# A change to a kernel

A Trainium2 kernel in raw Bass. Each change is traced through the code before it is run; then its result is given, and at the end why.

## The inputs

From the reference program:

~~~python
kernel_name = 'mk_gnn_ffn_d1_gnn_r8_4cca5f'
~~~

The reference program's inputs, by name, type and shape:

~~~text
x: float32 [6250, 256]
src: int32 [100000]
dst: int32 [100000]
edge_weight: float32 [100000]
L0_gnn_weight: float32 [32, 256]
L0_gnn_gamma: float32 [256]
L0_gnn_beta: float32 [256]
L0_ffn_W_gat: float32 [256, 16]
L0_ffn_att_src: float32 [4, 4]
L0_ffn_att_dst: float32 [4, 4]
L0_ffn_b_gat: float32 [16]
L0_ffn_ln_gamma: float32 [16]
L0_ffn_ln_beta: float32 [16]
L0_ffn_W1: float32 [4, 256, 512]
L0_ffn_b1: float32 [4, 512]
L0_ffn_W2: float32 [4, 512, 256]
L0_ffn_b2: float32 [4, 256]
L0_ffn_edge_index: int32 [2, 131072]
~~~

## The kernel

This version passes the check below. Parts that the changes do not touch are left out, as marked.

~~~python
import concourse.bass as bass
import concourse.mybir as mybir
from contextlib import ExitStack, contextmanager
P = 128
IDX = [[0, 1, 2, 3, 4, 5, 6, 7], [1, 0, 3, 2, 5, 4, 7, 6], [2, 3, 0, 1, 6, 7, 4, 5], [3, 2, 1, 0, 7, 6, 5, 4],
       [4, 5, 6, 7, 0, 1, 2, 3], [5, 4, 7, 6, 1, 0, 3, 2], [6, 7, 4, 5, 2, 3, 0, 1], [7, 6, 5, 4, 3, 2, 1, 0]]
SIGN = [[1, 1, 1, 1, 1, 1, 1, 1], [1, -1, 1, -1, 1, -1, -1, 1], [1, -1, -1, 1, 1, 1, -1, -1],
        [1, 1, -1, -1, 1, -1, 1, -1], [1, -1, -1, -1, -1, 1, 1, 1], [1, 1, -1, 1, -1, -1, -1, 1],
        [1, 1, 1, -1, -1, 1, -1, -1], [1, -1, 1, 1, -1, -1, 1, -1]]
BIG = 1e30
EPS = 1e-5
class Chain:
    def __init__(self, eng, sem):
        self.eng, self.sem, self.base, self.n, self.turn = eng, sem, 0, 0, None
    def value(self):
        return self.base + self.n if self.turn is None else self.turn + (self.base + self.n)
    def __call__(self, ins):
        self.mark(ins)
        self.wait()
    def mark(self, ins):
        ins.then_inc(self.sem, 1)
        self.n += 1
    def wait(self):
        self.eng.wait_ge(self.sem, self.value())
    @contextmanager
    def loop(self, first, end, per):
        self.base, self.n = self.base + self.n - first * per, 0
        with self.eng.Fori(first, end) as i:
            self.turn = i * per
            yield i
            assert self.n == per, (self.n, per)
        self.base, self.n, self.turn = self.base + end * per, 0, None
def gnn_moe(nc, x, src, dst, edge_weight, gnn_w, gnn_gamma, gnn_beta, w_gat, att_src, att_dst, b_gat,
            ln_gamma, ln_beta, w1, b1, w2, b2, edge_index, out):
    f32, bf16, i32, u32 = mybir.dt.float32, mybir.dt.bfloat16, mybir.dt.int32, mybir.dt.uint32
    ALU, ACT, AX = mybir.AluOpType, mybir.ActivationFunctionType, mybir.AxisListType
    N, D = x.shape
    NT = -(-N // P)
    NP = NT * P
    LAST = N - (NT - 1) * P
    E1 = src.shape[0]
    FULL = E1 // P
    REST = E1 - FULL * P
    ROWB = -(-(FULL + 1 + NT + 1) // P)
    STEPS = FULL + 1 + NT
    HS = 13
    TURNS = 32
    assert TURNS * 2 * HS >= STEPS and (TURNS + 1) * 2 * HS <= ROWB * P
    WW = 4
    assert (NT - 1) % WW == 0
    E2 = edge_index.shape[1]
    RUN = E2 // P
    GT = 4
    HT = 16
    RT = RUN // (2 * HT)
    assert RT == TURNS and RUN % (2 * HT) == 0
    CH = 2 * HT
    NE, FF = w1.shape[0], w1.shape[2]
    H = w_gat.shape[1] // NE
    HE = H * NE
    KD = D // P
    MF = FF // P
    TB = 2 * P
    FT = NP // TB
    assert FT * TB + P == NP and FT < TURNS and FT % 2 == 0
    LOADS = 7
    LN = NT // LOADS
    CT = 3
    LAG = 2
    N0 = CT + 2
    N1 = N0 + (NT - 1) // 2
    W = HE + 2 * H
    LF = H + HE
    SINK = E2
    def dram(name, shape, dt=f32):
        return nc.dram_tensor(name, shape, dt).ap()
# ... lines 77 to 87 left out
    with ctx:
        def sb(name, shape, dt=f32):
            return ctx.enter_context(nc.sbuf_tensor(name, shape, dt))
        def sem(name):
            return ctx.enter_context(nc.semaphore(name))
        regA = sb("regA", [P, NT * D])
        xa = regA[:, :].rearrange("p (n d) -> p n d", n=NT)
        gnn = regA[:, :].rearrange("p (k n) -> p k n", k=KD)
        regB = sb("regB", [P, NT * D])
        acc = regB[:, :].rearrange("p (k n) -> p k n", k=KD)
        x3T = acc
        regC = sb("regC", [P, 2 * HS * (D + P)])
        rows = regC[:, 0:2 * HS * D].rearrange("p (a s d) -> p a s d", a=2, s=HS)
        onehot = regC[:, 2 * HS * D:2 * HS * (D + P)].rearrange("p (a s d) -> p a s d", a=2, s=HS)
        w1s = regC[:, 0:NE * KD * FF].rearrange("p (e k f) -> p e k f", e=NE, k=KD)
        w2s = regC[:, NE * KD * FF:NE * KD * FF + NE * MF * D].rearrange("p (e k f) -> p e k f", e=NE, k=MF)
        iokb = regC[:, 0:ROWB * P].bitcast(i32)
        ham4 = regC[:, ROWB * P:ROWB * P + D]
        st1 = regC[:, 2 * ROWB * P:2 * ROWB * P + NT * 6].rearrange("p (n s) -> p n s", n=NT)
        EX = NE * (KD * FF + MF * D)
        EXB = EX + NE * D
        oltb = regC[:, EXB:EXB + GT * P].bitcast(bf16).rearrange("p (a b c) -> p a b c", a=2, b=GT)
        assert EXB + GT * P <= 2 * HS * (D + P)
        b2s = regC[0:1, EX:EX + NE * D].rearrange("p (e d) -> p e d", e=NE)
        RD = 3 * ROWB * P
        erow = regB[:, 0:RD].rearrange("p (c q e) -> p c q e", c=ROWB, q=3)
        eint = regB[:, RD:2 * RD].bitcast(i32).rearrange("p (c q e) -> p c q e", c=ROWB, q=3)
        strow = regB[:, 2 * RD:3 * RD].rearrange("p (c q e) -> p c q e", c=ROWB, q=3)
        before = regB[:, 3 * RD:3 * RD + ROWB * ROWB * P // 2].bitcast(bf16).rearrange("p (c k) -> p c k", c=ROWB)
        adraw = regA[:, 0:H * RUN].rearrange("p (t h) -> p t h", h=H)
        adst = regA[:, H * RUN:2 * H * RUN].rearrange("p (h t) -> p h t", h=H)
        at = 2 * H * RUN
        yo = regA[:, at:at + 2 * NE * D].rearrange("p (a e d) -> p a e d", a=2, e=NE)
        at += 2 * NE * D
        lc = regA[:, at:at + 2 * CH * W].rearrange("p (a t w) -> p a t w", a=2, t=CH)
        at += 2 * CH * W
        hc = regA[:, at:at + W * CH].rearrange("p (w t) -> p w t", w=W)
        assert at + W * CH <= NT * D
        regE = sb("regE", [P, 4 * ROWB * P + 16])
        stcol = regE[:, 0:RD].rearrange("p (q k) -> p q k", q=3)
        step_src = regE[:, RD:RD + ROWB * P].bitcast(u32)
        xin = regE[:, 0:2 * D].rearrange("p (a d) -> p a d", a=2)
        x2o = regE[:, 2 * D:4 * D].rearrange("p (a d) -> p a d", a=2)
        x3 = regE[:, 4 * D:6 * D].rearrange("p (a d) -> p a d", a=2)
        olt = regE[:, 6 * D:6 * D + 2 * GT * P].rearrange("p (a b c) -> p a b c", a=2, b=GT)
        at = 6 * D + 2 * GT * P
        run4 = regE[:, at:at + GT * GT * NT].rearrange("p (a b c) -> p a b c", a=GT, b=GT)
        at += GT * GT * NT
        ub = regE[:, at:at + GT * P // 2].bitcast(bf16).rearrange("p (a b) -> p a b", a=GT)
        assert at + GT * P // 2 <= 4 * ROWB * P + 16
        icol = regE[:, 0:RUN].bitcast(i32)
        hold = regE[:, RUN:2 * RUN]
# ... lines 140 to 143 left out
        lo = sb("lo", [P, RUN + HT], bf16)
        hi = sb("hi", [P, RUN + HT], bf16)
        ol = sb("ol", [P, 2, HT, P], bf16)
        ohf = sb("ohf", [P, 2 * HT * NT], bf16)
        oh = ohf[:, :].rearrange("p (a b c) -> p a b c", a=2, b=HT)
        olf = ol[:, :, :, :].rearrange("p a b c -> p (a b c)").bitcast(f32)
        hh = olf[:, 0:MF * TB].rearrange("p (m t) -> p m t", m=MF)
        at = MF * TB
# ... lines 152 to 158 left out
        iof = sb("iof", [P, P])
        iob = sb("iob", [P, P], bf16)
# ... lines 161 to 167 left out
        ZC = 148
        ZR = (E2 + NP) * H // P // ZC
# ... lines 170 to 179 left out
        CB = -(-NP // 512)
# ... lines 181 to 190 left out
        jki = sb("jki", [P, ROWB], i32)
        wins = sb("wins", [1, 2 * TURNS, 16], i32)
        idxr = sb("idxr", [P, 2, 16], u32)
        cnt = sb("cnt", [P, NT])
        basef = sb("basef", [P, NT])
        tots = sb("tots", [P, NT])
        totx = sb("totx", [P, NT + 1])
        gm = sb("gm", [P, GT, NT])
        posr = sb("posr", [P, 2, HT], u32)
        payr = sb("payr", [P, 2, HT, 2])
        tt = sb("tt", [P, KD, P])
        xt = sb("xt", [P, KD, P])
        stn = sb("stn", [P, 6])
        mvn = sb("mvn", [P, 2])
        sdn = sb("sdn", [P, 1])
        rsn = sb("rsn", [P, 1])
        nbn = sb("nbn", [P, 1])
        wg = sb("wg", [P, KD, W])
        attb = sb("attb", [P, 2, HE])
        wt = sb("wt", [P, HE])
        tab = sb("tab", [P, NT, W])
        vcol = sb("vcol", [P, 1])
        runp = sb("runp", [P, 4])
        runi = sb("runi", [P, 1], i32)
        posf = sb("posf", [P, GT])
# ... lines 216 to 226 left out
        arow = sb("arow", [P, W])
        grow = sb("grow", [P, 2, HT, W])
        gidx = sb("gidx", [P, 2, HT], u32)
        ham = grow[:, :, :, :].rearrange("p a b c -> p (a b c)")[:, 0:KD * D].rearrange("p (k d) -> p k d", k=KD)
        last = sb("last", [P, W])
        cin = sb("cin", [P, 4, LF])
        cout = sb("cout", [P, 2, LF])
        same = lo[:, 0:RUN]
        nfirst = sb("nfirst", [P, 1])
        fidx = sb("fidx", [P, 1], u32)
# ... lines 237 to 246 left out
        YB = NT * D // ((NE + 1) * D)
        YR = YB + 2 * HS * (D + P) // ((NE + 1) * D)
        PARTS = ((0, NT // 4 * 2), (NT // 4 * 2, NT))
        def gate(n):
            return f4[1][:, n * NE:(n + 1) * NE]
        diag = regE[:, 0:2 * NE * P].rearrange("p (a e c) -> p a e c", a=2, e=NE)
        def ring(b):
            reg, k = (regB, b) if b < YB else (regC, b - YB)
            return reg[:, k * (NE + 1) * D:(k + 1) * (NE + 1) * D].rearrange("p (e d) -> p e d", e=NE + 1)
        bank = [ctx.enter_context(nc.psum_tensor(f"bank{i}", [P, 512], f32)) for i in range(8)]
        def slot(s):
            return bank[s % 7][:, 0:D]
        SB = HS - 7
# ... lines 260 to 262 left out
        s_gat = sem("s_gat")
        s_par = sem("s_par")
        s_cst = sem("s_cst")
        s_cstv = sem("s_cstv")
        s_mv1, s_sd1, s_rs1, s_x1, s_x1d = sem("s_mv1"), sem("s_sd1"), sem("s_rs1"), sem("s_x1"), sem("s_x1d")
        s_rows, s_rowsd, s_bef, s_ik, s_iku, s_strow, s_dl, s_tr, s_win, s_wind = [
            sem(n) for n in ("s_rows", "s_rowsd", "s_bef", "s_ik", "s_iku", "s_strow", "s_dl", "s_tr", "s_win", "s_wind")]
        s_v = sem("s_v")
        s_idx, s_oh, s_hist, s_sel, s_step, s_acc = [sem(n) for n in ("s_idx", "s_oh", "s_hist", "s_sel", "s_step", "s_acc")]
        s_row = [sem("s_row0"), sem("s_row1")]
        s_zero, s_adz = sem("s_zero"), sem("s_adz")
# ... lines 274 to 283 left out
        s_wexp, s_noded, s_seidx, s_ads, s_srt, s_k0, s_arow, s_adr = [
            sem(n) for n in ("s_wexp", "s_noded", "s_seidx", "s_ads", "s_srt", "s_k0", "s_arow", "s_adr")]
        s_gidx = sem("s_gidx")
        s_grow = [sem("s_grow0"), sem("s_grow1")]
        s_sc, s_ww, s_lc = sem("s_sc"), sem("s_ww"), sem("s_lc")
        s_lcd = [sem("s_lcd0"), sem("s_lcd1")]
        s_up, s_hh, s_dn, s_yo = sem("s_up"), sem("s_hh"), sem("s_dn"), sem("s_yo")
        s_yd = [sem("s_yd0"), sem("s_yd1")]
        s_cin, s_ctr, s_ce, s_cx, s_cb, s_cbt, s_fidx, s_frow, s_fe, s_fx, s_fst, s_fixed = [
            sem(n) for n in ("s_cin", "s_ctr", "s_ce", "s_cx", "s_cb", "s_cbt", "s_fidx", "s_frow", "s_fe", "s_fx",
                             "s_fst", "s_fixed")]
        s_esum = [sem("s_esum0"), sem("s_esum1")]
        s_dis, s_uns, s_gnn = sem("s_dis"), sem("s_uns"), sem("s_gnn")
        s_uidx, s_urow, s_usel, s_uprod, s_uv = [sem(n) for n in ("s_uidx", "s_urow", "s_usel", "s_uprod", "s_uv")]
        s_tt, s_begun, s_begun_v = [sem(n) for n in ("s_tt", "s_begun", "s_begun_v")]
        s_ma, s_mx, s_sqv, s_sqa = sem("s_ma"), sem("s_mx"), sem("s_sqv"), sem("s_sqa")
        s_yl = [sem(f"s_yl{i}") for i in range(YR)]
        s_cmb, s_cmbp, s_gate, s_diag, s_sum = [sem(n) for n in ("s_cmb", "s_cmbp", "s_gate", "s_diag", "s_sum")]
        OB = 4
        s_out = [sem(f"s_out{i}") for i in range(OB)]
        def each(ap, n):
            return ap.unsqueeze(2).to_broadcast([ap.shape[0], ap.shape[1], n])
        def every(ap, n):
            return ap.unsqueeze(1).to_broadcast([ap.shape[0], n, ap.shape[1]])
        block = ctx.enter_context(nc.Block())
        @block.sync
        def _(sp):
            sp.sem_inc(s_hist, 2)
            sp.sem_inc(s_hh, MF)
            sp.sem_inc(s_yo, 2)
# ... lines 314 to 324 left out
            with nc.allow_non_contiguous_dma(reason="short parameter vectors"):
# ... lines 326 to 331 left out
                FN = (E1 - 1) // P
# ... lines 333 to 344 left out
                for g in range(4):
                    sp.dma_start(ham4[32 * g:32 * g + 32, :], gnn_w[:, :]).then_inc(s_par, 16)
                sp.dma_start(gam[:, :], gnn_gamma.rearrange("(m p) -> p m", p=P)).then_inc(s_par, 16)
                sp.dma_start(bet[:, :], gnn_beta.rearrange("(m p) -> p m", p=P)).then_inc(s_par, 16)
                sp.dma_start(wg[:, :, 0:HE], w_gat.rearrange("(k p) f -> p k f", p=P)).then_inc(s_par, 16)
                for q, a in ((0, att_src), (1, att_dst)):
                    sp.dma_start(attb[:, q, :], a.rearrange("h e -> (h e)").partition_broadcast(P)).then_inc(s_par, 16)
                for q, a in ((0, b_gat), (1, ln_gamma), (2, ln_beta)):
                    sp.dma_start(gatp[:, q, :], a.partition_broadcast(P)).then_inc(s_par, 16)
                for e in range(NE):
                    sp.dma_start(b1s[:, e, :], b1[e, :].rearrange("(m p) -> p m", p=P)).then_inc(s_par, 16)
            sp.wait_ge(s_rows, 1)
            sp.dma_start(rows_d.rearrange("(c p) w -> p c w", p=P), erow[:, :, :, :].rearrange("p c q e -> p c (q e)")).then_inc(s_rowsd, 16)
            for c in range(LOADS):
                sp.wait_ge(s_x1, c + 1)
# ... lines 360 to 364 left out
            sp.wait_ge(s_wind, 16)
            sp.dma_start(wins[:, :, 0:HS], win_d[0:2 * TURNS * HS].rearrange("(o a s) -> o a s", o=1, s=HS)).then_inc(s_wind, 16)
            sp.wait_ge(s_zero, 2)
            sp.dma_start(adst_d.rearrange("(p q t) h -> p q (t h)", p=P, q=ZR), every(zero[:, :], ZR)).then_inc(s_adz, 16)
            sp.dma_start(sorted_d.rearrange("(p q t) w -> p q (t w)", p=P, q=HT), every(zero[:, 0:P], HT)).then_inc(s_adz, 16)
            sp.dma_start(sums_d[SINK:SINK + 1, :], sinkrow[:, :]).then_inc(s_adz, 16)
            sp.wait_ge(s_gnn, 1)
            for e in range(NE):
                sp.dma_start(w1s[:, e, :, :], w1[e].rearrange("(k p) f -> p k f", p=P)).then_inc(s_wexp, 16)
                sp.dma_start(w2s[:, e, :, :], w2[e].rearrange("(k p) f -> p k f", p=P)).then_inc(s_wexp, 16)
            sp.dma_start(b2s, b2.rearrange("(a e) d -> a e d", a=1)).then_inc(s_wexp, 16)
            def load_x(n, hf, rows_n=P):
                sp.wait_ge(s_px, n + 1)
                sp.dma_start(xin[0:rows_n, hf, :], x[bass.ds(n * P, rows_n), :]).then_inc(s_xin[hf], 16)
            def store_x2(n, hf):
                sp.wait_ge(s_x2, n + 1)
                sp.dma_start(x2_d[bass.ds(n * P, P), :], x2o[:, hf, :]).then_inc(s_x2d[hf], 16)
            with sp.Fori(0, (NT - 1) // 2) as i:
                load_x(i * 2, 0)
# ... lines 384 to 398 left out
            def store_y(t):
                for a in range(2):
                    sp.wait_ge(s_yo, t * (2 * NE) + (2 * NE + 1 + a))
                    sp.dma_start(y_d[bass.ds(t * TB + a * P, P), :, :], yo[:, a, :, :]).then_inc(s_yd[a], 16)
            for t in range(LAG):
                store_y(t)
            sp.wait_ge(s_ads, 16 * NT)
            sp.dma_start(adraw, adst_d[0:E2, :].rearrange("(p t) h -> p t h", p=P)).then_inc(s_adr, 16)
            def store_sums(t, hf):
                sp.wait_ge(s_lc, t + 1)
                sp.dma_start(sums_d[0:E2, :].rearrange("(p t) w -> p t w", p=P)[:, bass.ds(t * CH, CH), :],
                             lc[:, hf, :, :]).then_inc(s_lcd[hf], 16)
            AHEAD = 4
# ... lines 412 to 427 left out
            def store_out(k):
                m = P if k < NT - 1 else LAST
                sp.wait_ge(s_cmbp if k % 2 else s_cmb, k // 2 + 1)
                sp.dma_start(out[k * P:k * P + m, :], ring(k % YR)[0:m, NE, :]).then_inc(s_out[k % OB], 16)
            LEAD = 4
# ... lines 433 to 447 left out
        def _(pool):
# ... lines 449 to 459 left out
            pool.wait_ge(s_iku, 1)
            pool.wait_ge(s_rowsd, 16)
            for c in range(ROWB):
                pool.indirect_dma_start(strow[:, c, :, :].rearrange("p q e -> p (q e)"), None, rows_d,
                                        bass.IndirectOffsetOnAxis(ap=iku[:, c:c + 1], axis=0)).then_inc(s_strow, 16)
            pool.wait_ge(s_x1d, 16 * LOADS)
            with pool.Fori(0, TURNS) as i:
                for hf in range(2):
                    pool.wait_ge(s_idx, i * 2 + (hf + 1))
                    pool.sem_inc(s_begun, 1)
                    for s in range(HS):
                        pool.indirect_dma_start(rows[:, hf, s, :], None, x1_d,
                                                bass.IndirectOffsetOnAxis(ap=idxr[:, hf, s:s + 1], axis=0)
                                                ).then_inc(s_row[hf], 16)
            pool.wait_ge(s_uns, 1)
            uns = pool.value_load(unsorted[0:1, 0:1], min_val=0, max_val=1)
            with pool.If(uns > 0):
                with pool.Fori(0, FULL + 1) as k:
                    pool.wait_ge(s_uidx, k + 1)
                    pool.sem_inc(s_begun, 1)
                    pool.indirect_dma_start(rows[:, 0, 0, :], None, x1_d,
                                            bass.IndirectOffsetOnAxis(ap=idxr[:, 0, 0:1], axis=0)).then_inc(s_urow, 16)
            pool.wait_ge(s_adz, 16 * 3)
            with pool.Fori(0, RT) as i:
                for hf in range(2):
                    for g in range(HT // GT):
                        pool.wait_ge(s_pos, i * (2 * HT // GT) + (hf * (HT // GT) + g + 1))
                        pool.sem_inc(s_begun, 1)
                        for t in range(g * GT, (g + 1) * GT):
                            pool.indirect_dma_start(sorted_d, bass.IndirectOffsetOnAxis(ap=posr[:, hf, t:t + 1], axis=0),
                                                    payr[:, hf, t, :], None, bounds_check=E2 - 1,
                                                    oob_is_err=False).then_inc(s_scat[hf], 16)
            pool.wait_ge(s_tab, NT)
            pool.wait_ge(s_seidx, 1)
# ... lines 494 to 503 left out
            with pool.Fori(0, RT) as i:
                for hf in range(2):
                    pool.wait_ge(s_gidx, i * 2 + (hf + 1))
                    pool.sem_inc(s_begun, 1)
                    with pool.If(run > i * CH + hf * HT):
                        for t in range(HT):
                            pool.indirect_dma_start(grow[:, hf, t, :], None, node_d,
                                                    bass.IndirectOffsetOnAxis(ap=gidx[:, hf, t:t + 1], axis=0)
                                                    ).then_inc(s_grow[hf], 16)
# ... lines 513 to 524 left out
        def _(act):
            act.wait_ge(s_cstv, 1)
            for c in range(LOADS + 1):
                if c < LOADS:
                    part = slice(c * LN, (c + 1) * LN)
                    act.wait_ge(s_mv1, c + 1)
                    act.activation(sd1[:, part], mv1[:, part, 1], ACT.Sqrt, bias=eps[:, :], scale=1.0).then_inc(s_sd1, 1)
                if c:
                    act.wait_ge(s_rs1, c)
                    for n in range((c - 1) * LN, c * LN):
                        ins = act.activation(xa[:, n, :], xa[:, n, :], ACT.Identity, bias=nb1[:, n:n + 1], scale=rs1[:, n:n + 1])
                    ins.then_inc(s_x1, 1)
            def olt_copy(g, par, tp):
                act.wait_ge(s_trp, g + 1)
                act.wait_ge(s_g, g + 2)
                one = bank[par][:, :].bitcast(bf16)[:, 0:GT * P]
                act.activation(oltb[:, par, :, :].rearrange("p a b -> p (a b)"), one, ACT.Copy)
                act.activation(olt[:, par, :, :].rearrange("p a b -> p (a b)"), one, ACT.Copy).then_inc(s_olt, 1)
            def rank(G, gi):
                act.wait_ge(s_r, G + 1)
                act.wait_ge(s_g, G + 1)
                act.activation(run4[:, gi, :, :].rearrange("p a b -> p (a b)"), bank[3][:, 0:GT * NT], ACT.Copy).then_inc(s_t, 1)
                olt_copy(G + 1, (gi + 1) % 2, None)
            def next_tanh(n):
                act.activation(tt[:, :, :], gnn[:, :, bass.ds(n * P, P)], ACT.Copy).then_inc(s_tt, 1)
            def node(n, hf, gi, turn, ahead=True):
                if gi == 0 and not (isinstance(n, int) and n == 0):
                    act.wait_ge(s_tabp, n)
                    act.activation(tab[:, bass.ds(n - 1, 1), :].rearrange("p a w -> p (a w)"), bank[7][:, 0:W], ACT.Copy).then_inc(s_tab, 1)
                if gi == 1:
                    act.wait_ge(s_mvn, n + 1)
                    act.activation(sdn[:, :], mvn[:, 1:2], ACT.Sqrt, bias=eps[:, :], scale=1.0).then_inc(s_sdn, 1)
                    act.wait_ge(s_x2d[hf], (turn + 1) * 16)
                    act.activation(x2o[:, hf, :], bank[5][:, 0:D], ACT.Copy).then_inc(s_x2, 1)
                    if ahead:
                        next_tanh(n + 1)
                if gi == 3:
                    act.wait_ge(s_x3t, n + 1)
                    act.activation(xt[:, :, :], bank[6][:, 0:D].rearrange("p (k n) -> p k n", k=KD), ACT.Copy)
                    act.activation(x3T[:, :, bass.ds(n * P, P)], bank[6][:, 0:D].rearrange("p (k n) -> p k n", k=KD),
                                   ACT.Copy).then_inc(s_x3c, 1)
            def gnn_block(b, w=512):
                act.wait_ge(s_bo, b + 1)
                for m in range(KD):
                    ins = act.activation(gnn[:, m, bass.ds(b * 512, w)], bank[5 + m][:, 0:w], ACT.Copy)
                ins.then_inc(s_bc, 1)
            def turn(i, extra):
                for hf in range(2):
                    for gi in range(NG):
# ... lines 574 to 578 left out
                        if extra == "bn" and hf == 1 and gi == 0:
                            act.wait_ge(s_sdb, 1)
                            act.activation(sdb[:, :], mvb[:, :, 1], ACT.Sqrt, bias=eps[:, :], scale=1.0).then_inc(s_sdb, 1)
                        if extra == "tanh":
                            k = hf * NG + gi
                            act.wait_ge(s_bnr, 1)
                            for m in range(KD):
                                part = gnn[:, m, k * (NP // 8):(k + 1) * (NP // 8)]
                                act.activation(part, part, ACT.Tanh, bias=bib[:, m:m + 1], scale=scb[:, m:m + 1]).then_inc(s_tanh, 1)
                        if extra == "nodes":
                            node(i * 2 + (hf - 2 * N0), hf, gi, i - N0)
# ... lines 590 to 593 left out
            NG = HT // GT
# ... lines 595 to 608 left out
            def gelu(i, e, m, T):
                act.wait_ge(s_up, i * (NE * MF) + (e * MF + m + 1))
                act.activation(hh[:, m, 0:T], bank[m][:, 0:T], ACT.Gelu, bias=b1s[:, e, m:m + 1], scale=1.0).then_inc(s_hh, 1)
            def outputs(i, e, halves=2):
                for a in range(halves):
                    act.wait_ge(s_dn, i * (2 * NE) + (halves * e + a + 1))
                    if e == 0:
                        act.wait_ge(s_yd[a], (i + 1) * 16)
                    act.activation(yo[:, a, e, :], bank[4 + a][:, 0:D], ACT.Copy).then_inc(s_yo, 1)
            def experts(i, halves=2):
                T = halves * P
# ... lines 620 to 631 left out
            def exponentials(i):
                act.wait_ge(s_sc, i + 1)
                act.activation(rr[:, :, :], sc2[:, :, :], ACT.Exp)
                act.activation(ww[:, :, :], sc[:, :, :], ACT.Exp).then_inc(s_ww, 1)
# ... lines 636 to 650 left out
            def diagonals(n):
                j = n // 2
                if j >= 2:
                    act.wait_ge(s_sum, j - 1)
                for e in range(NE):
                    ins = act.activation(diag[:, j % 2, e, :], ident[:, :], ACT.Copy, scale=gate(n)[:, e:e + 1])
                ins.then_inc(s_diag, 1)
            def sum_copy(n):
                act.wait_ge(s_sum, n // 2 + 1)
                act.activation(ring(n % YR)[:, NE, :], bank[2 + n // 2 % 2][:, 0:D], ACT.Copy).then_inc(s_cmbp, 1)
            for q, (n0, n1) in enumerate(PARTS):
                hs = slice(n0 * H, n1 * H)
# ... lines 663 to 665 left out
                act.wait_ge(s_sqv, q + 1)
                act.activation(t49[:, 0, n0:n1], t49[:, 0, n0:n1], ACT.Sqrt, bias=eps[:, :], scale=1.0).then_inc(s_sqa, 1)
                act.wait_ge(s_ma, 2 * q + 2)
                act.activation(f4[2][:, hs], f4[2][:, hs], ACT.Exp).then_inc(s_mx, 1)
# ... lines 670 to 677 left out
        def _(dve):
# ... lines 679 to 708 left out
            v(dve.tensor_tensor(strow[:, :, 0, :], eint[:, :, 1, :], eint[:, :, 2, :], ALU.is_gt))
            dve.tensor_reduce(disorder[:, :], strow[:, :, 0, :], AX.XY, ALU.max).then_inc(s_dis, 1)
            def stats(c):
                dve.wait_ge(s_x[c], 16 if c < LOADS - 1 else 32)
                for n in range(c * LN, (c + 1) * LN):
                    ins = dve.bn_stats(st1[:, n, :], xa[:, n, :])
                v(ins)
                for n in range(c * LN, (c + 1) * LN):
                    ins = dve.bn_aggr(mv1[:, n, :], st1[:, n, :])
                ins.then_inc(s_mv1, 1)
            def norms(c):
                part = slice(c * LN, (c + 1) * LN)
                dve.wait_ge(s_sd1, c + 1)
                v(dve.reciprocal(rs1[:, part], sd1[:, part]))
                dve.scalar_tensor_tensor(nb1[:, part], mv1[:, part, 0], -1.0, rs1[:, part], ALU.mult, ALU.mult).then_inc(s_rs1, 1)
            WALK = 3
# ... lines 725 to 729 left out
            v(dve.tensor_scalar(disorder[:, :], bank[0][:, ROWB:ROWB + 1], 1.0, None, ALU.min))
            dve.tensor_copy(unsorted[:, :], disorder[:, :]).then_inc(s_uns, 1)
            v(dve.tensor_tensor(ikf[:, :], pidf[:, :], bank[0][:, 0:ROWB], ALU.subtract))
            v(dve.scalar_tensor_tensor(ikf[:, :], ikf[:, :], disorder[:, :], bank[0][:, 0:ROWB], ALU.mult, ALU.add))
            dve.tensor_copy(iku[:, :], ikf[:, :]).then_inc(s_iku, 1)
            v(dve.tensor_tensor(jkf[:, :], pidf[:, :], ikf[:, :], ALU.subtract))
            v(dve.tensor_scalar(jkf[:, :], jkf[:, :], float(NT - 1), float(P), ALU.min, ALU.mult))
            dve.tensor_copy(jki[:, :], jkf[:, :]).then_inc(s_win, 1)
            for c in range(WALK, LOADS):
                stats(c)
                norms(c - 1)
            norms(LOADS - 1)
            dve.wait_ge(s_strow, 16 * ROWB)
            for c in range(ROWB):
                ins = dve.tensor_scalar(strow[:, c, 1, :], strow[:, c, 1, :], jkf[:, c:c + 1], None, ALU.subtract)
            ins.then_inc(s_dl, 1)
            for q in range(3):
                dve.wait_ge(s_tr, q + 1)
                v.mark(dve.tensor_copy(stcol[:, q, 0:4 * P], bank[1 + 2 * q][:, :]))
                v.mark(dve.tensor_copy(stcol[:, q, 4 * P:ROWB * P], bank[2 + 2 * q][:, 0:(ROWB - 4) * P]))
            v.wait()
            v(dve.tensor_copy(step_src, stcol[:, 0, :]))
            dve.wait_ge(s_gat, 32)
            v.mark(dve.tensor_scalar(pay[:, 0:RUN, 1], sint[:, :], float(N - 1), 0.0, ALU.min, ALU.max))
            v(dve.tensor_scalar(pay[:, 0:RUN, 0], kint[:, :], 0.0, 2.0**33, ALU.is_lt, ALU.mult))
            v(dve.tensor_tensor(pay[:, 0:RUN, 0], pay[:, 0:RUN, 0], kint[:, :], ALU.add))
            v(dve.tensor_scalar(pay[:, 0:RUN, 0], pay[:, 0:RUN, 0], float(N), None, ALU.min))
            v(dve.tensor_copy(kint[:, :], pay[:, 0:RUN, 0]))
            v(dve.tensor_single_scalar(sint[:, :], kint[:, :], P - 1, ALU.bitwise_and))
            v(dve.tensor_copy(lo[:, 0:RUN], sint[:, :]))
            v(dve.tensor_single_scalar(sint[:, :], kint[:, :], 7, ALU.arith_shift_right))
            v(dve.tensor_copy(hi[:, 0:RUN], sint[:, :]))
            dve.wait_ge(s_par, 16 * 16)
            dve.memset(grow[:, :, :, :].rearrange("p a b c -> p (a b c)")[:, KD * D:], 0.0)
            S8 = D // 8
            for q in range(8):
                r = slice(32 * (q % 4), 32 * (q % 4) + 32)
                for p in range(8):
                    j = IDX[p][q]
                    dve.tensor_scalar(ham[r, q // 4, p * S8:(p + 1) * S8], ham4[r, j * S8:(j + 1) * S8],
                                      float(SIGN[p][q]), None, ALU.mult)
            for k in range(KD):
                for q in range(2):
                    v(dve.tensor_tensor(wt[:, :], wg[:, k, 0:HE], attb[:, q, :], ALU.mult))
                    v(dve.tensor_reduce(wg[:, k, HE + q * H:HE + (q + 1) * H], wt[:, :].rearrange("p (h e) -> p h e", h=H),
                                        AX.X, ALU.add))
            v(dve.memset(regB[:, :], 0.0))
            def weighted(k, hf, s):
                return dve.tensor_scalar(onehot[:, hf, s, :], iof[:, :], stcol[:, 1, bass.ds(k, 1)],
                                         stcol[:, 2, bass.ds(k, 1)], ALU.is_equal, ALU.mult)
            for hf in range(2):
                dve.tensor_copy(idxr[:, hf, 0:HS], step_src[:, hf * HS:(hf + 1) * HS]).then_inc(s_idx, 1)
            for hf in range(2):
                for s in range(HS):
                    ins = weighted(hf * HS + s, hf, s)
                ins.then_inc(s_sel, 1)
            regs = [dve.alloc_register(f"win{s}") for s in range(HS)]
            dve.wait_ge(s_wind, 32)
            with dve.Fori(0, TURNS) as i:
                for hf in range(2):
                    dve.wait_ge(s_hist, i * 2 + (hf + 1))
                    at = i * CH + hf * HT
                    dve.tensor_tensor(ol[:, hf, :, :], every(iob[:, :], HT), each(lo[:, bass.ds(at, HT)], P), ALU.is_equal)
                    dve.tensor_tensor(oh[:, hf, :, :], every(iob[:, 0:NT], HT), each(hi[:, bass.ds(at, HT)], NT),
                                      ALU.is_equal).then_inc(s_oh, 1)
                    dve.load(regs, wins[0:1, bass.ds(i * 2 + hf, 1), 0:HS])
                    for s in range(HS):
                        k = i * (2 * HS) + (hf * HS + s)
                        w = dve.snap(regs[s], min_val=0, max_val=(NT - 1) * P)
                        dve.wait_ge(s_step, k + 1)
                        dve.wait_ge(s_acc, k + SB)
                        dve.tensor_tensor(acc[:, :, bass.ds(w, P)], acc[:, :, bass.ds(w, P)],
                                          slot(s).rearrange("p (k n) -> p k n", k=KD), ALU.add).then_inc(s_acc, 1)
                        ins = weighted(k + 2 * HS, hf, s)
                    ins.then_inc(s_sel, 1)
                    dve.tensor_copy(idxr[:, hf, 0:HS], step_src[:, bass.ds((i + 1) * (2 * HS) + hf * HS, HS)]).then_inc(s_idx, 1)
            dve.wait_ge(s_sel, 2 * TURNS + 2)
            dve.wait_ge(s_acc, 2 * HS * TURNS + SB)
            uns = dve.value_load(unsorted[0:1, 0:1], min_val=0, max_val=1)
            with dve.If(uns > 0):
                u = Chain(dve, s_uv)
                wide = onehot[:, 0, 0:WW, :]
                dve.wait_ge(s_idx, 2 * TURNS + 2)
                u(dve.tensor_scalar(dcol[:, 0, :], iof[:, 0:WW], float(-P), float(-P), ALU.mult, ALU.add))
                with u.loop(0, FULL + 1, 1 + (NT - 1) // WW * 5) as k:
                    dve.tensor_copy(idxr[:, 0, 0:1], step_src[:, bass.ds(k, 1)]).then_inc(s_uidx, 1)
                    u(dve.tensor_scalar(dcol[:, 1, :], dcol[:, 0, :], stcol[:, 1, bass.ds(k, 1)], None, ALU.add))
                    for g in range((NT - 1) // WW):
                        u(dve.tensor_tensor(wide, every(iof[:, :], WW), each(dcol[:, 1, :], P), ALU.is_equal))
                        u.mark(dve.tensor_scalar(dcol[:, 1, :], dcol[:, 1, :], float(-WW * P), None, ALU.add))
                        u(dve.tensor_scalar(wide, wide, stcol[:, 2, bass.ds(k, 1)], None, ALU.mult))
                        dve.sem_inc(s_usel, 1)
                        dve.wait_ge(s_uprod, k * ((NT - 1) // WW) + (g + 1))
# ... lines 823 to 826 left out
                    dve.sem_inc(s_begun_v, 1)
            dve.sem_inc(s_gnn, 1)
            dve.wait_ge(s_hist, 2 * TURNS + 2)
            v(dve.tensor_copy(cnt[:, :], bank[7][:, 0:NT]))
            dve.tensor_tensor(vcol[:, :], cnt[:, NT - 1:NT], above[:, LAST:LAST + 1], ALU.mult).then_inc(s_cnt, 1)
# ... lines 832 to 846 left out
            def partition_of(out, pos):
                return dve.tensor_scalar(out, pos, runp[:, 1:2], runp[:, 2:3], ALU.mult, ALU.add)
            def place(out, pos, part):
                return dve.scalar_tensor_tensor(out, part, runp[:, 3:4], pos, ALU.mult, ALU.add)
            def onehots(G, hf, gi):
                g0 = gi * GT
                dve.tensor_tensor(ol[:, hf, g0:g0 + GT, :], every(iob[:, :], GT), each(lo[:, bass.ds(G * GT, GT)], P), ALU.is_equal)
                dve.tensor_tensor(oh[:, hf, g0:g0 + GT, :], every(iob[:, 0:NT], GT), each(hi[:, bass.ds(G * GT, GT)], NT),
                                  ALU.is_equal).then_inc(s_ol, 1)
            for g in range(HT // GT - 1):
                onehots(g, 0, g)
            def gnn_stats(b, w=512):
                dve.wait_ge(s_bc, b + 2)
                for m in range(KD):
                    ins = dve.bn_stats(stb[:, m, bass.ds(b, 1), :].rearrange("p a s -> p (a s)"), gnn[:, m, bass.ds(b * 512, w)])
                ins.then_inc(s_bn, 1)
            NG = HT // GT
            def products(G, hf, gi):
                g0 = gi * GT
                dve.wait_ge(s_g, G + 3)
                dve.tensor_tensor(gm[:, :, :], bank[4][:, 0:GT * NT].rearrange("p (a b) -> p a b", a=GT),
                                  oh[:, hf, g0:g0 + GT, :], ALU.mult).then_inc(s_gm, 1)
            def sums(G, i, hf, gi, meanwhile=None):
                g0 = gi * GT
                dve.wait_ge(s_gm, G + 1)
                v.mark(dve.tensor_reduce(posf[:, :], gm[:, :, :], AX.X, ALU.add))
                if gi == 0 and not (isinstance(i, int) and i == 0):
                    dve.wait_ge(s_scat[hf], i * (16 * HT))
                dve.tensor_copy(payr[:, hf, g0:g0 + GT, :], pay[:, bass.ds(i * CH + (hf * HT + g0), GT), :])
                if meanwhile:
                    meanwhile()
                v.wait()
                v(partition_of(posq[:, :], posf[:, :]))
                place(posr[:, hf, g0:g0 + GT], posf[:, :], posq[:, :]).then_inc(s_pos, 1)
            def rank(i, hf, gi):
                G = i * (2 * NG) + (hf * NG + gi)
# ... lines 883 to 889 left out
                def ahead():
                    onehots(G + (NG - 1), hf if gi == 0 else 1 - hf, (gi - 1) % NG)
# ... lines 892 to 895 left out
            def node(n, hf, gi):
                if gi == 0:
                    dve.wait_ge(s_px, n + 3)
                    v(dve.bn_stats(stn[:, :], bank[5][:, 0:D]))
                    dve.sem_inc(s_begun_v, 1)
                    dve.bn_aggr(mvn[:, :], stn[:, :]).then_inc(s_mvn, 1)
                if gi == 1:
                    dve.wait_ge(s_sdn, n + 1)
                    v(dve.reciprocal(rsn[:, :], sdn[:, :]))
                    dve.wait_ge(s_x2, n + 1)
                    dve.tensor_scalar(x3[:, hf, :], bank[5][:, 0:D], mvn[:, 0:1], rsn[:, :], ALU.subtract, ALU.mult).then_inc(s_x3, 1)
# ... lines 907 to 927 left out
            RG = 2 * 2 * NG
# ... lines 929 to 986 left out
            def chunk(i, j):
                t = i * 2 + j
                for hf in range(2):
# ... lines 990 to 995 left out
                    v(dve.tensor_copy(hc[:, :, hf * HT:(hf + 1) * HT], grow[:, hf, :, :].rearrange("p t w -> p w t")))
                    dve.tensor_copy(gidx[:, hf, :], pay[:, bass.ds((t + 1) * CH + hf * HT, HT), 1]).then_inc(s_gidx, 1)
                tc = bass.ds(t * CH, CH)
                v(dve.tensor_tensor(sc[:, :, :], hc[:, HE:HE + H, :], adst[:, :, tc], ALU.add))
# ... lines 1000 to 1023 left out
            def chunk_or_none(i, j):
                t, before_n = i * 2 + j, v.n
                with dve.If(gathered > t * CH):
                    chunk(i, j)
                with dve.Else():
                    dve.sem_inc(s_v, v.n - before_n)
                    dve.sem_inc(s_gidx, 2)
                    dve.sem_inc(s_sc, 1)
                    dve.sem_inc(s_lc, 1)
# ... lines 1033 to 1071 left out
            def h3(ap):
                return ap.rearrange("p (n h) -> p n h", h=H)
            def he(ap):
                return ap.rearrange("p (n f) -> p n f", f=HE)
            def bc(ap):
                return each(ap, NE)
            def g3(ap):
                return ap.rearrange("p (g e) -> p g e", e=NE)
            def score(q, n0, n1):
                C = n1 - n0
# ... lines 1082 to 1157 left out
        def _(pe):
            pe.wait_ge(s_bef, 1)
            pe.wait_ge(s_cstv, 1)
            for k in range(ROWB):
                for c in range(ROWB):
                    pe.matmul(bank[0][:, k:k + 1], before[:, c, k * P:(k + 1) * P], onesb[:, :], start=c == 0, stop=c == ROWB - 1)
            pe.wait_ge(s_dis, 1)
            pe.wait_ge(s_cst, 1)
            pe.matmul(bank[0][:, ROWB:ROWB + 1], ones[:, :], disorder[:, :], start=True, stop=True).then_inc(s_ik, 1)
            pe.wait_ge(s_dl, 1)
            pe.wait_ge(s_cst, 2)
            for q in range(3):
                for c in range(ROWB):
                    ins = pe.transpose(bank[1 + 2 * q + c // 4][:, (c % 4) * P:(c % 4 + 1) * P], strow[:, c, q, :], ident[:, :])
                ins.then_inc(s_tr, 1)
            pe.wait_ge(s_zero, 1)
            pe.matmul(bank[7][:, 0:NT], zero[:, 0:P], zero[:, 0:NT], start=True, stop=False, skip_group_check=True)
            with pe.Fori(0, TURNS) as i:
                for hf in range(2):
                    pe.wait_ge(s_oh, i * 2 + (hf + 1))
                    for t in range(HT):
                        ins = pe.matmul(bank[7][:, 0:NT], ol[:, hf, t, :], oh[:, hf, t, :], start=False, stop=False, skip_group_check=True)
                    ins.then_inc(s_hist, 1)
                    pe.wait_ge(s_row[hf], (i + 1) * (16 * HS))
                    pe.wait_ge(s_sel, i * 2 + (hf + 1))
                    for s in range(HS):
                        pe.wait_ge(s_acc, i * (2 * HS) + (hf * HS + s + 1))
                        for m in range(KD):
                            ins = pe.matmul(slot(s)[:, m * P:(m + 1) * P], rows[:, hf, s, m * P:(m + 1) * P],
                                            onehot[:, hf, s, :], start=True, stop=True)
                        ins.then_inc(s_step, 1)
            uns = pe.value_load(unsorted[0:1, 0:1], min_val=0, max_val=1)
            with pe.If(uns > 0):
                with pe.Fori(0, FULL + 1) as k:
                    pe.wait_ge(s_urow, (k + 1) * 16)
                    for g in range((NT - 1) // WW):
                        pe.wait_ge(s_usel, k * ((NT - 1) // WW) + (g + 1))
                        for m in range(KD):
                            ins = pe.matmul(bank[m][:, :], rows[:, 0, 0, m * P:(m + 1) * P],
                                            onehot[:, 0, 0:WW, :].rearrange("p a b -> p (a b)"), start=True, stop=True)
                        ins.then_inc(s_uprod, 1)
            pe.wait_ge(s_cnt, 1)
            pe.wait_ge(s_acc, 2 * HS * TURNS + SB)
            pe.matmul(bank[6][:, 0:NT], above[:, :], cnt[:, :], start=True, stop=True)
            pe.matmul(bank[6][:, 64:64 + NT], ones[:, :], cnt[:, :], start=True, stop=True)
            pe.matmul(bank[6][:, 128:129], ones[:, :], vcol[:, :], start=True, stop=True).then_inc(s_pre, 1)
            def gnn_block(b, w=512):
                pe.wait_ge(s_bc, b + 1)
                for m in range(KD):
                    for k in range(KD):
                        ins = pe.matmul(bank[5 + m][:, 0:w], ham[:, k, m * P:(m + 1) * P], acc[:, k, bass.ds(b * 512, w)],
                                        start=k == 0, stop=k == KD - 1)
                ins.then_inc(s_bo, 1)
            NG = HT // GT
            def transposes(hf, gi, par):
                for t in range(GT):
                    ins = pe.transpose(bank[par][:, :].bitcast(bf16)[:, t * P:(t + 1) * P], ol[:, hf, gi * GT + t, :], identb[:, :])
                ins.then_inc(s_trp, 1)
            def rank(i, hf, gi):
                G = i * (2 * NG) + (hf * NG + gi)
# ... lines 1218 to 1233 left out
            def places(G, hf, gi):
                g0 = gi * GT
                prev = run4[:, (gi - 1) % GT, GT - 1, :]
                pe.wait_ge(s_u, G + 1)
                pe.wait_ge(s_gm, G)
                for t in range(GT):
                    tb = prev if t == 0 else run4[:, gi, t - 1, :]
                    pe.matmul(bank[4][:, t * NT:(t + 1) * NT], olt[:, gi % 2, t, :], tb, start=True, stop=False, skip_group_check=True)
                    ins = pe.matmul(bank[4][:, t * NT:(t + 1) * NT], ub[:, t, :], oh[:, hf, g0 + t, :], start=False, stop=True,
                                    skip_group_check=True)
                ins.then_inc(s_g, 1)
            def node_rows(n):
                pe.wait_ge(s_x3c, n + 1)
                for k in range(KD):
                    ins = pe.matmul(bank[7][:, 0:W], xt[:, k, :], wg[:, k, :], start=k == 0, stop=k == KD - 1)
                ins.then_inc(s_tabp, 1)
# ... lines 1250 to 1301 left out
            def up(i, e, m, T):
                pe.wait_ge(s_hh, i * (NE * MF) + (e * MF + m + 1))
                for k in range(KD):
                    ins = pe.matmul(bank[m][:, 0:T], w1s[:, e, k, m * P:(m + 1) * P], x3T[:, k, bass.ds(i * TB, T)],
                                    start=k == 0, stop=k == KD - 1)
                ins.then_inc(s_up, 1)
            def down(i, e, halves=2):
                pe.wait_ge(s_hh, i * (NE * MF) + ((e + 2) * MF))
                for a in range(halves):
                    pe.wait_ge(s_yo, i * (2 * NE) + (halves * e + a + 3 - halves))
                    for k in range(MF):
                        pe.matmul(bank[4 + a][:, 0:D], hh[:, k, a * P:(a + 1) * P], w2s[:, e, k, :], start=k == 0, stop=False)
                    ins = pe.matmul(bank[4 + a][:, 0:D], ones[0:1, 0:P], b2s[0:1, e, :], start=False, stop=True)
                    ins.then_inc(s_dn, 1)
            def experts(i, halves=2):
                T = halves * P
                for e in range(NE):
                    up(i, e, 0, T)
                    up(i, e, 1, T)
                    if e:
                        down(i, e - 1, halves)
                    elif not (isinstance(i, int) and i == 0):
                        down(i - 1, NE - 1)
                    up(i, e, 2, T)
                    up(i, e, 3, T)
# ... lines 1327 to 1348 left out
_INS = ["x", "src", "dst", "edge_weight", "L0_gnn_weight", "L0_gnn_gamma", "L0_gnn_beta", "L0_ffn_W_gat",
        "L0_ffn_att_src", "L0_ffn_att_dst", "L0_ffn_b_gat", "L0_ffn_ln_gamma", "L0_ffn_ln_beta", "L0_ffn_W1",
        "L0_ffn_b1", "L0_ffn_W2", "L0_ffn_b2", "L0_ffn_edge_index"]
def kernel(**inputs):
# ... lines 1353 to 1358 left out
    for name in _INS:
        a = _np.ascontiguousarray(inputs[name])
        arrays[f"in_{name}_dram"] = a
        args.append(nc.dram_tensor(f"in_{name}_dram", a.shape, _mybir.dt.from_np(a.dtype), kind="ExternalInput").ap())
    shape = inputs["x"].shape
    args.append(nc.dram_tensor("out_0_dram", shape, _mybir.dt.float32, kind="ExternalOutput").ap())
# ... lines 1365 to 1368 left out
~~~

## The check

Each version is built for the chip and then run in the instruction-level simulator with its race detector on. The run must end, and the outputs must be finite and agree with the reference within bounds. A version can fail by a data race, a semaphore race, a deadlock, NaN or inf, wrong values, a read of memory that it has not written, or a refusal by the build. The simulator fills memory that was never written with NaN and refuses most reads of bytes that still belong to an earlier tile.

## Change 1, to the kernel above

~~~diff
--- before.py
+++ after.py
@@ -102,7 +102,6 @@
         w1s = regC[:, 0:NE * KD * FF].rearrange("p (e k f) -> p e k f", e=NE, k=KD)
         w2s = regC[:, NE * KD * FF:NE * KD * FF + NE * MF * D].rearrange("p (e k f) -> p e k f", e=NE, k=MF)
         iokb = regC[:, 0:ROWB * P].bitcast(i32)
-        ham4 = regC[:, ROWB * P:ROWB * P + D]
         st1 = regC[:, 2 * ROWB * P:2 * ROWB * P + NT * 6].rearrange("p (n s) -> p n s", n=NT)
         EX = NE * (KD * FF + MF * D)
         EXB = EX + NE * D
@@ -200,6 +199,7 @@
         payr = sb("payr", [P, 2, HT, 2])
         tt = sb("tt", [P, KD, P])
         xt = sb("xt", [P, KD, P])
+        ham4 = xt[:, :, :].rearrange("p k c -> p (k c)")
         stn = sb("stn", [P, 6])
         mvn = sb("mvn", [P, 2])
         sdn = sb("sdn", [P, 1])
@@ -293,7 +293,7 @@
             sem(n) for n in ("s_cin", "s_ctr", "s_ce", "s_cx", "s_cb", "s_cbt", "s_fidx", "s_frow", "s_fe", "s_fx",
                              "s_fst", "s_fixed")]
         s_esum = [sem("s_esum0"), sem("s_esum1")]
-        s_dis, s_uns, s_gnn = sem("s_dis"), sem("s_uns"), sem("s_gnn")
+        s_dis, s_uns, s_gnn, s_ham = [sem(n) for n in ("s_dis", "s_uns", "s_gnn", "s_ham")]
         s_uidx, s_urow, s_usel, s_uprod, s_uv = [sem(n) for n in ("s_uidx", "s_urow", "s_usel", "s_uprod", "s_uv")]
         s_tt, s_begun, s_begun_v = [sem(n) for n in ("s_tt", "s_begun", "s_begun_v")]
         s_ma, s_mx, s_sqv, s_sqa = sem("s_ma"), sem("s_mx"), sem("s_sqv"), sem("s_sqa")
@@ -534,6 +534,14 @@
                     for n in range((c - 1) * LN, c * LN):
                         ins = act.activation(xa[:, n, :], xa[:, n, :], ACT.Identity, bias=nb1[:, n:n + 1], scale=rs1[:, n:n + 1])
                     ins.then_inc(s_x1, 1)
+            act.wait_ge(s_par, 16 * 16)
+            S8 = D // 8
+            for q in range(8):
+                r = slice(32 * (q % 4), 32 * (q % 4) + 32)
+                for p in range(8):
+                    j = IDX[p][q]
+                    act.activation(ham[r, q // 4, p * S8:(p + 1) * S8], ham4[r, j * S8:(j + 1) * S8], ACT.Copy,
+                                   scale=float(SIGN[p][q])).then_inc(s_ham, 1)
             def olt_copy(g, par, tp):
                 act.wait_ge(s_trp, g + 1)
                 act.wait_ge(s_g, g + 2)
@@ -739,6 +747,10 @@
                 stats(c)
                 norms(c - 1)
             norms(LOADS - 1)
+            dve.wait_ge(s_rowsd, 16)
+            v.mark(dve.memset(regB[:, 0:2 * RD], 0.0))
+            v.mark(dve.memset(regB[:, 3 * RD:], 0.0))
+            v.mark(dve.memset(grow[:, :, :, :].rearrange("p a b c -> p (a b c)")[:, KD * D:], 0.0))
             dve.wait_ge(s_strow, 16 * ROWB)
             for c in range(ROWB):
                 ins = dve.tensor_scalar(strow[:, c, 1, :], strow[:, c, 1, :], jkf[:, c:c + 1], None, ALU.subtract)
@@ -749,6 +761,16 @@
                 v.mark(dve.tensor_copy(stcol[:, q, 4 * P:ROWB * P], bank[2 + 2 * q][:, 0:(ROWB - 4) * P]))
             v.wait()
             v(dve.tensor_copy(step_src, stcol[:, 0, :]))
+            def weighted(k, hf, s):
+                return dve.tensor_scalar(onehot[:, hf, s, :], iof[:, :], stcol[:, 1, bass.ds(k, 1)],
+                                         stcol[:, 2, bass.ds(k, 1)], ALU.is_equal, ALU.mult)
+            for hf in range(2):
+                dve.tensor_copy(idxr[:, hf, 0:HS], step_src[:, hf * HS:(hf + 1) * HS]).then_inc(s_idx, 1)
+            v.mark(dve.memset(regB[:, 2 * RD:3 * RD], 0.0))
+            for hf in range(2):
+                for s in range(HS):
+                    ins = weighted(hf * HS + s, hf, s)
+                ins.then_inc(s_sel, 1)
             dve.wait_ge(s_gat, 32)
             v.mark(dve.tensor_scalar(pay[:, 0:RUN, 1], sint[:, :], float(N - 1), 0.0, ALU.min, ALU.max))
             v(dve.tensor_scalar(pay[:, 0:RUN, 0], kint[:, :], 0.0, 2.0**33, ALU.is_lt, ALU.mult))
@@ -760,38 +782,15 @@
             v(dve.tensor_single_scalar(sint[:, :], kint[:, :], 7, ALU.arith_shift_right))
             v(dve.tensor_copy(hi[:, 0:RUN], sint[:, :]))
             dve.wait_ge(s_par, 16 * 16)
-            dve.memset(grow[:, :, :, :].rearrange("p a b c -> p (a b c)")[:, KD * D:], 0.0)
-            S8 = D // 8
-            for q in range(8):
-                r = slice(32 * (q % 4), 32 * (q % 4) + 32)
-                for p in range(8):
-                    j = IDX[p][q]
-                    dve.tensor_scalar(ham[r, q // 4, p * S8:(p + 1) * S8], ham4[r, j * S8:(j + 1) * S8],
-                                      float(SIGN[p][q]), None, ALU.mult)
             for k in range(KD):
                 for q in range(2):
                     v(dve.tensor_tensor(wt[:, :], wg[:, k, 0:HE], attb[:, q, :], ALU.mult))
                     v(dve.tensor_reduce(wg[:, k, HE + q * H:HE + (q + 1) * H], wt[:, :].rearrange("p (h e) -> p h e", h=H),
                                         AX.X, ALU.add))
-            v(dve.memset(regB[:, :], 0.0))
-            def weighted(k, hf, s):
-                return dve.tensor_scalar(onehot[:, hf, s, :], iof[:, :], stcol[:, 1, bass.ds(k, 1)],
-                                         stcol[:, 2, bass.ds(k, 1)], ALU.is_equal, ALU.mult)
-            for hf in range(2):
-                dve.tensor_copy(idxr[:, hf, 0:HS], step_src[:, hf * HS:(hf + 1) * HS]).then_inc(s_idx, 1)
-            for hf in range(2):
-                for s in range(HS):
-                    ins = weighted(hf * HS + s, hf, s)
-                ins.then_inc(s_sel, 1)
             regs = [dve.alloc_register(f"win{s}") for s in range(HS)]
             dve.wait_ge(s_wind, 32)
             with dve.Fori(0, TURNS) as i:
                 for hf in range(2):
-                    dve.wait_ge(s_hist, i * 2 + (hf + 1))
-                    at = i * CH + hf * HT
-                    dve.tensor_tensor(ol[:, hf, :, :], every(iob[:, :], HT), each(lo[:, bass.ds(at, HT)], P), ALU.is_equal)
-                    dve.tensor_tensor(oh[:, hf, :, :], every(iob[:, 0:NT], HT), each(hi[:, bass.ds(at, HT)], NT),
-                                      ALU.is_equal).then_inc(s_oh, 1)
                     dve.load(regs, wins[0:1, bass.ds(i * 2 + hf, 1), 0:HS])
                     for s in range(HS):
                         k = i * (2 * HS) + (hf * HS + s)
@@ -803,6 +802,11 @@
                         ins = weighted(k + 2 * HS, hf, s)
                     ins.then_inc(s_sel, 1)
                     dve.tensor_copy(idxr[:, hf, 0:HS], step_src[:, bass.ds((i + 1) * (2 * HS) + hf * HS, HS)]).then_inc(s_idx, 1)
+                    dve.wait_ge(s_hist, i * 2 + (hf + 1))
+                    at = i * CH + hf * HT
+                    dve.tensor_tensor(ol[:, hf, :, :], every(iob[:, :], HT), each(lo[:, bass.ds(at, HT)], P), ALU.is_equal)
+                    dve.tensor_tensor(oh[:, hf, :, :], every(iob[:, 0:NT], HT), each(hi[:, bass.ds(at, HT)], NT),
+                                      ALU.is_equal).then_inc(s_oh, 1)
             dve.wait_ge(s_sel, 2 * TURNS + 2)
             dve.wait_ge(s_acc, 2 * HS * TURNS + SB)
             uns = dve.value_load(unsorted[0:1, 0:1], min_val=0, max_val=1)
@@ -1174,10 +1178,6 @@
             pe.matmul(bank[7][:, 0:NT], zero[:, 0:P], zero[:, 0:NT], start=True, stop=False, skip_group_check=True)
             with pe.Fori(0, TURNS) as i:
                 for hf in range(2):
-                    pe.wait_ge(s_oh, i * 2 + (hf + 1))
-                    for t in range(HT):
-                        ins = pe.matmul(bank[7][:, 0:NT], ol[:, hf, t, :], oh[:, hf, t, :], start=False, stop=False, skip_group_check=True)
-                    ins.then_inc(s_hist, 1)
                     pe.wait_ge(s_row[hf], (i + 1) * (16 * HS))
                     pe.wait_ge(s_sel, i * 2 + (hf + 1))
                     for s in range(HS):
@@ -1186,6 +1186,10 @@
                             ins = pe.matmul(slot(s)[:, m * P:(m + 1) * P], rows[:, hf, s, m * P:(m + 1) * P],
                                             onehot[:, hf, s, :], start=True, stop=True)
                         ins.then_inc(s_step, 1)
+                    pe.wait_ge(s_oh, i * 2 + (hf + 1))
+                    for t in range(HT):
+                        ins = pe.matmul(bank[7][:, 0:NT], ol[:, hf, t, :], oh[:, hf, t, :], start=False, stop=False, skip_group_check=True)
+                    ins.then_inc(s_hist, 1)
             uns = pe.value_load(unsorted[0:1, 0:1], min_val=0, max_val=1)
             with pe.If(uns > 0):
                 with pe.Fori(0, FULL + 1) as k:
~~~

### Trace

1. Hunks in order.
- `ham4` moves from `regC` columns `ROWB*P` onward to a view of `xt`.
- A semaphore `s_ham` is created.
- ACT gains 64 scaled copies `ham4` -> `ham` (`ham` is the head of `grow`), after `s_par` 256.
- DVE clears `regB[:, 0:2*RD]`, `regB[:, 3*RD:]` and the tail of `grow` early, after `s_rowsd`.
- DVE's first `s_idx`, the clear of `regB[:, 2*RD:3*RD]` and the first `s_sel` move ahead of the `pay`/`lo`/`hi` work.
- The old DVE `ham` loop, the `grow` clear and the full `regB` clear go.
- The histogram one-hots move to the end of each half turn on DVE, and the histogram matmuls likewise on PE (`s_hist`, `s_oh`, bank 7).

2. `ham4` storage. `xt` is `[P, KD, P]`, so the flat view has KD*P = D columns, the shape the four SP loads write. Does another writer touch `xt` before the 64 copies? The printed writer is ACT's `node`, at gi == 3, later on the same queue and behind `wait_ge(s_x3t, n + 1)`. The Trainium skill describes ACT as strict FIFO. The loads count in `s_par`: 4 (`ham4`) + 2 + 1 + 2 + 3 + NE. The passing code's total of 16 fixes NE = 4, so 256 is the whole set and no partial count can satisfy the wait.

3. Legality of the ACT copies. Input and output both use partitions `32*(q%4)` to +32, are fp32 in SBUF, and use `ACT.Copy` with an immediate scale of +1 or -1. `diagonals` also uses Copy with a scale, a pointer there; an immediate scale is permitted. Destinations cover all four quadrants times KD = 2 times 8 blocks, hence all of `ham`. The DVE memset starts at column `KD*D`, so it is disjoint.

4. Could ACT stop on `s_par`? SP issues those loads before `wait_ge(s_rows, 1)` and before its `s_x1` waits. ACT has already issued all LOADS `s_x1` increments by then. No cycle is formed.

5. Early `regB` clears. `erow` is read by SP's store to `rows_d`; `dve.wait_ge(s_rowsd, 16)` closes that at the full DMA count. `eint` has its printed reader on DVE, earlier in order and followed by a chained step. `before` is read by PE's bank 0 products, ahead of the matmul that increments `s_ik`; DVE has already consumed bank 0 for `ikf`. The matching wait is in an omitted stretch, but that bank read predates this change.

6. The middle, `strow`. Pool gathers write it; PE's transposes read it. The clear at `2*RD:3*RD` follows `wait_ge(s_tr, 3)`, so the third transpose set has completed and MATMULs complete in order. All four new memsets are `v.mark`ed. The first three sit before the `v.wait()` that follows the `stcol` copies, and the `strow` clear is covered by the next `v(...)`. Hence the first `acc` add follows the whole clear. Together 0:2RD, 2RD:3RD and 3RD: to the end cover `acc` completely, leaving no unwritten bytes.

7. Earlier `s_idx`: does Pool now gather over live `regC` data? `rows` overlays `iokb` and `st1`. `st1` is last read by `bn_aggr` in `stats(LOADS-1)`. DVE's following `norms` waits on `s_sd1`, which ACT raises only after the `s_mv1` from that aggregation. `ham4` no longer lives there, which removes the one later reader printed. `step_src` is waited through `v(...)` before `idxr` reads it. Pool's wait on `s_x1d` still precedes its gathers.

8. Banks. PE's first step writes banks 0 to 6, which DVE read into `stcol`. Formerly `s_oh` stood in front; it no longer does. The remaining `wait_ge(s_sel, 1)` is raised by a DVE instruction after the waited `stcol` copies, so the order holds.

9. Loop by hand, `s_hist` primed with 2. Turn 0, half 0: PE waits `s_row[0]` 208 and `s_sel` 1, both supplied before DVE's loop. Steps k = 0 to 12 alternate with DVE adds under `s_step` and `s_acc`. DVE raises `s_sel` and `s_idx`, passes `s_hist` 1, and raises `s_oh` to 1. PE, after step 12, passes `s_oh` 1 and raises `s_hist` to 3. Half 1 wants `s_hist` 2, already met.

10. Turn 1, half 0 wants `s_hist` 3, meaning the first use of `ol[:, 0]` finished. A middle turn, i = 16, half 1: DVE wants 34, and PE has raised 2 + 32 through turn 15. Turn 31, half 1: DVE wants 64, PE ends at 66, equal to `wait_ge(s_hist, 2 * TURNS + 2)` before bank 7 is read. Each `s_hist` wait points to an earlier half; no deadlock. `lo` and `hi` are complete before the loop through `v(...)`.

11. Removed block: it carried an implicit DVE-to-PE order for `ham`, through `s_cnt`. Who orders PE's `ham` reads now? No printed line waits on `s_ham`. `gnn_block` prints only `wait_ge(s_bc, b + 1)`; for b = 0 the source of that first count is left out.

12. Can another ACT increment cover it? ACT's 64 copies precede every `olt_copy`, `rank` and `gnn_block` on its FIFO queue, and ACT's updates fire on completion. PE's `places` reads `olt` and `run4`, which ACT writes, so the first ranking group must follow an ACT increment issued after `ham`. If `gnn_block(0)` follows that point on PE, `ham` is ordered. PE's `rank` and its surrounding `turn` are partly left out, so the position is not decided by printed lines. For b >= 1, `s_bc` from ACT closes it.

13. Unsorted branch: it starts after `s_sel` and `s_acc` totals and uses banks 0 and 1. The moved histogram uses bank 7 only. `rows[:, 0, 0, :]` is rewritten only after DVE's `s_uidx`, behind those totals. This closes.

14. Weighing: the clears, index starts and reordered loops close on `s_rowsd`, `s_tr`, `s_sel` and `s_hist`. The one open risk is PE's first `ham` read, a possible data race if `gnn_block(0)` precedes every ACT-sourced wait. The ranking dependency through `olt` plausibly closes it, since ACT copies `olt` only after finishing `ham`. The forecast is a narrow pass, with a data race as the alternative.

Verdict before the run: it passes the check (chance of passing: 56 in 100).

### Result

The version passed the check.

## Why change 1 passed

A near version failed with a data race:

~~~text
RaceCondition: Single-core race (core 0)
WRITE(regC) without proper synchronization with prior op READ(regC) which is Activation instruction #93, but this WRITE is only synchronized with Activation instructions through #56. The current op is SDMA packets on SWDGE queue 0 (qPoolDynamic) engines 0,1,2,3,4,5,6,7,8,9,10,11,12,13,14,15 (#10 on engine 0).
Prior Instruction I-1402 : ACT Activation out=[dt.float32@grow_set+384:[[768, 32], [1, 32]]] in=[dt.float32@regC_set+896:[[9984, 32], [1, 32]], 0, -1, 0] func=ActivationFunctionType.Copy  update:S[s_ham]++1
[cut]
~~~

From that version to this one:

~~~diff
--- before.py
+++ after.py
@@ -103,5 +103,4 @@
         w2s = regC[:, NE * KD * FF:NE * KD * FF + NE * MF * D].rearrange("p (e k f) -> p e k f", e=NE, k=MF)
         iokb = regC[:, 0:ROWB * P].bitcast(i32)
-        ham4 = regC[:, ROWB * P:ROWB * P + D]
         st1 = regC[:, 2 * ROWB * P:2 * ROWB * P + NT * 6].rearrange("p (n s) -> p n s", n=NT)
         EX = NE * (KD * FF + MF * D)
@@ -201,4 +200,5 @@
         tt = sb("tt", [P, KD, P])
         xt = sb("xt", [P, KD, P])
+        ham4 = xt[:, :, :].rearrange("p k c -> p (k c)")
         stn = sb("stn", [P, 6])
         mvn = sb("mvn", [P, 2])
~~~

The easiest place to break is the storage of `ham4`. The change moves the first `s_idx` increments ahead of the `pay`/`lo`/`hi` work, and the waits in front of Pool's first gathers into `rows`, `s_x1d` and `s_idx` last, count nothing that ACT does after its `s_x1` increments. `rows` starts at the head of `regC`. At the same time the `ham4` reads move from DVE, which formerly finished them before its own `s_idx`, to ACT, where each raises only `s_ham`, on which no printed line waits. Nothing therefore orders Pool's writes after ACT's reads.

What keeps it right is `ham4 = xt[:, :, :].rearrange("p k c -> p (k c)")`: the source is no longer in `regC`. The printed later writer of `xt` is ACT's `node`, behind `wait_ge(s_x3t, n + 1)`.

The near version kept `ham4 = regC[:, ROWB * P:ROWB * P + D]`. Its message names exactly this pair: an ACT Copy reading `regC_set+896` with `update:S[s_ham]++1`, then a `regC` write by `qPoolDynamic` packets, ordered only through Activation #56 while the read is #93. Offset 896 on partitions from 0 is consistent with ROWB = 7 and the start of `ham4`. The rule, that a write must be ordered after earlier reads of the same bytes, comes from the message.

On a chip. No chip run of this version is shown, and a pass in the simulator leaves that open.

The trace in hindsight. The forecast was right. Step 7 decided it, noting that `ham4` leaving `regC` "removes the one later reader printed"; step 2 closed the new storage. Neither said that only `s_ham` counts the moved reads, and step 14 gave the line no weight, naming PE's `ham` read "the one open risk".

Step 11 is true but names a late link: the removed block "carried an implicit DVE-to-PE order for `ham`, through `s_cnt`". The order already held sooner: DVE's `ham` writes preceded its `s_sel` increments, which PE awaits in its first turn. `s_cnt` was a later wait.

Step 8 is false in its detail that PE's "first step writes banks 0 to 6, which DVE read into `stcol`": `slot(0)` is bank 0 alone, steps 0 to 6 reach banks 0 to 6, and the `stcol` copies read banks 1 to 6, while bank 0 was read for `ikf`. Its conclusion stands, since the `s_sel` wait covers all of these DVE reads.

Steps 6, 9 and 10 recount correctly: the three `regB` ranges, `s_hist` from 2 to 66. Steps 5, 11 and 12 rested on left-out lines; step 14's "plausibly" was a guess. The pass settles the `ham` read for the simulator only.

To carry over. When reads of a buffer move to another engine while the signal that frees its overlay moves earlier, check that the overlay's next writer still waits on the new reader, or that the buffer has left the overlay.
